# A change to a kernel

A Trainium2 kernel in raw Bass. Each change is traced through the code before it is run; then its result is given, and at the end why.

## The inputs

From the reference program:

~~~python
kernel_name = 'mk_adj_resnorm_d1_adj_r2_5f6a17'
_drawn_inputs = setup_inputs
def setup_inputs(seed: int=0):
    np.random.seed(seed)
    _w = jnp.asarray
    def _rec_inputs():
        import jax
        import jax.numpy as jnp
        _gk = jax.random.key(seed)
        x = -9.806e-05 + 1 * jax.random.normal(jax.random.fold_in(_gk, 1), (2048, 128), jnp.float32)
        _a = jax.random.bernoulli(jax.random.fold_in(_gk, 2), 0.00195312, (2048, 2048))
        _a = jnp.logical_or(_a, jnp.swapaxes(_a, -1, -2))
        _a = jnp.logical_or(_a, jnp.eye(2048, dtype=bool))
        _af = _a.astype(jnp.float32)
        _af = _af * jax.random.uniform(jax.random.fold_in(_gk, 3), (2048, 2048), jnp.float32, 0.05, 1)
        adj = _af
        return (x, adj)
    x, adj = _rec_inputs()
    def _L0_gnn_setup():
        import jax, jax.numpy as jnp
        import numpy as np
        N_NODE = 2048
        N_FEA_IN = 128
        N_FEA_OUT = 128
        key = jax.random.key(seed)
        k_x, k_a, k_w, k_att = jax.random.split(key, 4)
        stdv_w = 1.0 / np.sqrt(N_FEA_OUT)
        stdv_a = 1.0 / np.sqrt(2 * N_FEA_OUT)
        X = jax.random.normal(k_x, (N_NODE, N_FEA_IN), dtype=jnp.float32)
        A = jax.random.uniform(k_a, (N_NODE, N_NODE), dtype=jnp.float32)
        W = jax.random.uniform(k_w, (N_FEA_IN, N_FEA_OUT), minval=-stdv_w, maxval=stdv_w, dtype=jnp.float32)
        a = jax.random.uniform(k_att, (1, 2 * N_FEA_OUT), minval=-stdv_a, maxval=stdv_a, dtype=jnp.float32)
        return {'X': X, 'A': A, 'W': W, 'a': a}
    _L0_gnn_all = _L0_gnn_setup()
    _L0_gnn_in = {k: v for k, v in _L0_gnn_all.items() if k in ('W', 'a')}
    del _L0_gnn_all
    return {'x': x, 'adj': adj, 'L0_gnn_W': _L0_gnn_in['W'], 'L0_gnn_a': _L0_gnn_in['a']}
def setup_inputs(seed=0):
    import zlib
    import numpy as np
    out = dict(_drawn_inputs(seed))
    spreads = {}
    factors = {}
    for name, (base, spread) in spreads.items():
        noise = np.random.default_rng([zlib.crc32(name.encode()), seed]).standard_normal(out[name].shape)
        drawn = base * np.exp(spread * noise) if base else spread * noise
        out[name] = jnp.asarray(drawn.astype(out[name].dtype))
    for name, factor in factors.items():
        out[name] = (out[name] * factor).astype(out[name].dtype)
    return out
~~~

## The kernel

This version passes the check below. Parts that the changes do not touch are left out, as marked.

~~~python
import concourse.bass as bass
from concourse import mybir
from contextlib import ExitStack
import numpy as np
P = 128
W = 512
FEAT = 128
SLOPE = 0.01
EPS = 1e-5
NONE = 30000.0
TINY = 1e-18
NODES = 2048
NB = NODES // P
NS = 2 * NB - 1
BATCH = ((0, 8), (8, 16), (16, 20), (20, 24), (24, 28), (28, NS))
EARLY = 3
LOGS_AT = {2: 3, 5: 4, 9: 5}
EXPS_AT = {3: 3, 6: 4, 10: 5}
LOWS_AT = {3: 3, 7: 4, 11: 5}
WEIGHTS_AT = {1: 1, 4: 2, 8: 3}
CROW = 9
IDLE_FROM = 11
OWN_CASTS = 2
CAST_AT = ((1,), (2,), (3,), (4, 5), (6,), (7, 8), (9,), (10, 11), (12,), (13,), (14,), (15,))
LRING = 3
OWN = 11
LAG = 2
XG = 4
SUMS_AT = ((0,), (), (1,), (2,), (3,), (4, 5), (6,), (7, 8), (9,), (10, 11), (12,), (13,), (14,), (15,), (), ())
HALVED = NB - 1
LAST = 2 * NB + NB - HALVED
ITEMS = ([(t // NB, t % NB, 0, 2) for t in range(NB + HALVED)]
         + [(1, J, c, 1) for c in range(2) for J in range(HALVED, NB)])
FULL = NB + HALVED
PARTS = ((0, 4), (4, 4), (8, 4), (12, 2), (14, 2))
R = 128
R2 = 96
DSCALE = 8 * float(np.log(2.0))
def constants():
    q = np.arange(P)
    b = (q % 32) // NB
    cols = [np.where(b == 0, 1.0 - SLOPE, 0.0), np.where(b == 0, q % NB, -(q % NB)), 1.0 - b, -1.0 * b]
    rows = np.concatenate([np.arange(NB) + NB - 1.0, np.arange(NS) * 1.0, np.arange(NB) * P + P - 1.0, np.arange(NB) * P])
    cst = np.concatenate([np.stack(cols, 1), np.broadcast_to(rows, (P, rows.size))], 1).astype(np.float32)
    before = (q[:, None] < q[None, :]).astype(np.float32)
    ids = np.stack(np.broadcast_arrays(P * np.arange(NB)[None, :], q[:, None]), 2).astype(np.float32)
    return cst, before, ids
def graph_attention_layernorm(nc, xT, x, adjT, w, wT, a2, cst, before, ids, out):
    F32 = mybir.dt.float32
    F16 = mybir.dt.float16
    BF16 = mybir.dt.bfloat16
    I32 = mybir.dt.int32
    U32 = mybir.dt.uint32
    ALU = mybir.AluOpType
    ACT = mybir.ActivationFunctionType
    AX = mybir.AxisListType
    N = NODES
    NC = N // W
    H = N // 2
    NG = 3
    ctx = ExitStack()
    with ctx:
        def sb(name, shape, dt=F32):
            return ctx.enter_context(nc.sbuf_tensor(name, shape, dt))
        def sem(name):
            return ctx.enter_context(nc.semaphore(name))
        def dram(name, shape, dt=F32):
            return nc.dram_tensor(name, shape, dt, kind="Internal").ap()
        A = sb("A", [P, 2, NB, 2, H], F16)
        stage = sb("stage", [P, NG * H])
        rrow = sb("rrow", [P, N])
        crow = sb("crow", [P, N])
        D = sb("D", [P, 2, NS, P], F16)
# ... lines 74 to 78 left out
        E = sb("E", [P, NB, R], F16)
# ... lines 80 to 92 left out
        ident = sb("ident", [P, P])
        a2s = sb("a2s", [P, 2])
        split = sb("split", [P, 2, NB], U32)
# ... lines 96 to 112 left out
        xTs = tmp
        wTs = stage[:, N:N + FEAT]
        ws = stage[:, N + FEAT:N + 2 * FEAT]
        wa = stage[:, N + 2 * FEAT:N + 4 * FEAT].rearrange("p (i q) -> p i q", i=2)
        vals = xws[:, 0:5 * NB].bitcast(BF16).rearrange("p (i b v) -> p i b v", i=2, v=5)
        tri = xws[:, 640:640 + P]
# ... lines 119 to 125 left out
        left = xws[:, 968:968 + NB]
        rst = xws[0:NB, 512:512 + P]
        slot_hot = xws[0:NB, 480:480 + NS]
        rowtop = xws[0:1, 384:384 + P]
        counted = [stage[:, i * H:(i + 1) * H].bitcast(BF16) for i in range(2)]
        cmp3 = xws[:, 1024:1024 + NB * (NB - 1)].rearrange("p (j b) -> p j b", j=NB)
        spread = xws[:, 1536:1536 + NB * NB]
        onesr = xws[:, 1792:1792 + P]
        flags = [D[:, :, :, :].rearrange("p a s j -> p (a s j)")[:, i * N:(i + 1) * N].bitcast(BF16) for i in range(3)]
        lowhot = flags[0].rearrange("p (b j) -> p b j", b=NB)
        hot = flags[2][:, 0:NB * NB]
        hot3 = hot.rearrange("p (m j) -> p m j", m=NB)
        highhot = flags[2][:, NB * NB:2 * NB * NB].rearrange("p (b h) -> p b h", b=NB)
        moved = flags[1][:, 0:NB * 5 * NB].rearrange("p (b v h) -> p b v h", b=NB, v=5)
        ramp16 = wgt
        raw_late = [A[:, 1, b, :, :].rearrange("p a i -> p (a i)").bitcast(F32) for b in range(NB)]
        raw = raw_late + raw_late[1:] + [spare[:, :]]
        lz = [tmp[:, 0:H], tmp[:, H:N]]
        wx = [stage[:, 0:W]] + [zlate[:, :]] * 3
        xw_c = stage[:, N + FEAT:N + 2 * FEAT + 1]
        L_t = [stage[:, i * H:(i + 1) * H] for i in range(LRING)]
        BT = rrow
        Bn = crow[:, :].bitcast(F16).rearrange("p (b d f) -> p b d f", b=NB, d=2)
        B16 = D[:, :, :, :].rearrange("p a s j -> p (a s j)")[:, 0:2 * N].rearrange("p (b d f) -> p b d f", b=NB, d=2)
        HT = rrow
        xs = stage[:, 0:N]
        y = crow[:, :].rearrange("p (b f) -> p b f", b=NB)
        d_xw = dram("d_xw", [N, FEAT])
        d_b = dram("d_b", [N, 2 * FEAT], F16)
        def of_block(b):
            return (b // 3, b % 3 * (FEAT + 1)) if b < 12 else (5 + (b - 12) // 2, b % 2 * (FEAT + 1))
        ps = ctx.enter_context(nc.psum_tensor("ps", [P, 8, W], F32))
        num = [ps[:, c, :] for c in range(NC)]
        num2 = [ps[:, 2 * i:2 * i + 2, :].rearrange("p c w -> p (c w)") for i in range(2)]
        sum_bank = [2, 3, 6, 7]
        bt = [ps[:, NC + c, :] for c in range(NC)]
        names = """b_late warm_sb p_rst rst_sb slot_hot p_slot in_w in_x0 in_x1 in_x2 in_x3 in_ws in_c p_wa wa_sb p_row p_col r_even r_odd rcol_sb ccol_sb p_xw xw_sb xw_out
            const ramp flags flags_used flags_sum own vals_r vals_c pv where hots p_place perm_r perm_c rs_ready cs_ready thr hot p_pre top p_top rowtop cmax crow_t crow_sb
            slots_ready mask_ready hi_done hi_dve lo_dve e_zero e_hi e_ready p_sums sums_hi sums_sb
            m_ready e_exp v d_z d_exp d_lo bias_ready w_exp w_hi w_lo num_ready
            lz_ready sq_done ln_done sub_done exp_done att_ready bt_added bt_sb bt3_sb b_t b_sb bt0_sb b_t0 b0_sb b_out
            b_lo b_in0 b_in1 b_in2 b_in3 ht ht_sb h_t x_in var std y_ready stored""".split()
        names += [f"g{i}" for i in range(NB)] + [f"xws_in{i}" for i in range(NB // XG)]
        S = {n: sem(n) for n in names}
        block = ctx.enter_context(nc.Block())
        def wait_lo(engine, n):
            engine.wait_ge(S["lo_dve"], n + 1)
        def low_part(engine, n):
            h, b = divmod(n, NB)
            return engine.scalar_tensor_tensor(A[:, h, b, 1, :], raw[n], ecol[:, b:b + 1], A[:, h, b, 0, :], ALU.mult, ALU.subtract)
        def added_upto(t):
            return 2 * min(t, FULL) + max(0, t - FULL)
        def num_of(t):
            return num2[t % 2] if t < FULL else num[t % 4]
        def att_before(t):
            if t < FULL:
                return t - 1
            return FULL if t % 4 // 2 == (FULL - 1) % 2 else FULL - 1
        def wide(t):
            return W * ITEMS[t][3]
        def batch(i):
            s0, s1 = BATCH[i]
            z = zlate[:, 0:(s1 - s0) * P] if i >= 2 else tmp[:, i * H:(i + 1) * H]
            return (z, [D[:, d, s0:s1, :].rearrange("p s j -> p (s j)") for d in range(2)], s1)
        @block.sync
        def _(sp):
            sp.dma_start(wTs[:, :], wT).then_inc(S["in_w"], 16)
            sp.dma_start(a2s[:, :], a2).then_inc(S["in_w"], 16)
            for c in range(NC):
                sp.dma_start(xTs[:, c * W:(c + 1) * W], xT[:, c * W:(c + 1) * W]).then_inc(S[f"in_x{c}"], 16)
            sp.dma_start(ws[:, :], w).then_inc(S["in_ws"], 16)
            sp.dma_start(tri[:, :], before).then_inc(S["in_c"], 16)
            sp.dma_start(idt[:, :, :], ids).then_inc(S["in_c"], 16)
            sp.dma_start(cstt[:, :], cst).then_inc(S["in_c"], 16)
            sp.wait_ge(S["xw_sb"], 2)
            sp.dma_start(d_xw.rearrange("(b p) f -> p b f", p=P), stage[:, 0:N].rearrange("p (b f) -> p b f", b=NB)
                         ).then_inc(S["xw_out"], 16)
            sp.wait_ge(S["bt_added"], NB * NC)
            sp.dma_start(xs.rearrange("p (b f) -> p b f", b=NB), x.rearrange("(b p) f -> p b f", p=P)).then_inc(S["x_in"], 16)
            sp.wait_ge(S["b_out"], 16 * (NB - 2))
            sp.wait_ge(S["b_late"], 32)
            for g in range(4):
                sp.dma_start(B16[:, 4 * g:4 * g + 4, :, :].rearrange("p b d f -> p b (d f)"),
                             d_b.rearrange("(b p) f -> p b f", p=P)[:, 4 * g:4 * g + 4, :]).then_inc(S[f"b_in{g}"], 16)
            for i, (b, n) in enumerate(PARTS):
                sp.wait_ge(S["y_ready"], i + 1)
                sp.dma_start(out.rearrange("(b p) f -> p b f", p=P)[:, b:b + n, :], y[:, b:b + n, :]).then_inc(S["stored"], 16)
            sp.wait_ge(S["stored"], 16 * len(PARTS))
        @block.gpsimd
        def _(pool):
            nc.gpsimd.memset(ident[:, :], 1.0).then_inc(S["const"], 1)
            nc.gpsimd.memset(epst[:, 0:1], EPS).then_inc(S["const"], 1)
            nc.gpsimd.memset(epst[:, 1:2], TINY).then_inc(S["const"], 1)
# ... lines 219 to 227 left out
            nc.gpsimd.iota(ramp16[:, :], pattern=[[1, N]], base=0, channel_multiplier=0,
                           allow_small_or_imprecise_dtypes=True).then_inc(S["ramp"], 1)
            nc.gpsimd.memset(onesb[:, :], 1.0).then_inc(S["const"], 1)
            nc.gpsimd.memset(above[:, NB - 1:NB], 0.0).then_inc(S["where"], 1)
# ... lines 232 to 234 left out
            nc.gpsimd.tensor_scalar(less[:, :], tri[:, :], 1.0, None, ALU.subtract).then_inc(S["pv"], 1)
            nc.gpsimd.tensor_tensor(where, idt[:, :, 0], idt[:, :, 1], ALU.add).then_inc(S["where"], 1)
            def values(i, col, n, done):
                nc.gpsimd.tensor_scalar(vals[:, i, :, 0:2], idt[:, :, :], 1.0 if i else 2.0, None, ALU.mult).then_inc(S["pv"], 1)
                nc.gpsimd.tensor_copy(vals[:, i, :, 2], col[:, :]).then_inc(S["pv"], 1)
                pool.wait_ge(S["pv"], n + 2)
                nc.gpsimd.tensor_tensor(left, col[:, :], vals[:, i, :, 2], ALU.subtract).then_inc(S["pv"], 1)
                pool.wait_ge(S["pv"], n + 3)
                nc.gpsimd.tensor_copy(vals[:, i, :, 3], left).then_inc(S["pv"], 1)
                pool.wait_ge(S["pv"], n + 4)
                nc.gpsimd.tensor_tensor(left, left, vals[:, i, :, 3], ALU.subtract).then_inc(S["pv"], 1)
                pool.wait_ge(S["pv"], n + 5)
                nc.gpsimd.tensor_copy(vals[:, i, :, 4], left).then_inc(S[done], 1)
# ... lines 248 to 254 left out
            def fetch(n):
                h, b = divmod(n, NB)
                if NB <= n < 2 * NB - 1:
                    wait_lo(pool, b + 1)
                nc.gpsimd.indirect_dma_start(
                    out=raw[n], out_offset=None, in_=rows,
                    in_offset=bass.IndirectOffsetOnAxis(ap=perm[:, 0, h, b:b + 1], axis=0)).then_inc(S[f"g{b}"], 16)
            for n in range(NB):
                fetch(n)
            pool.wait_ge(S["perm_c"], 1)
            pool.wait_ge(S["xw_out"], 16)
            for b in range(NB):
                if b == NB - 1:
                    pool.wait_ge(S["slots_ready"], 1)
                fetch(NB + b)
                nc.gpsimd.indirect_dma_start(
                    out=xws[:, b * FEAT:(b + 1) * FEAT], out_offset=None, in_=d_xw,
                    in_offset=bass.IndirectOffsetOnAxis(ap=perm[:, 1, 2, b:b + 1], axis=0)).then_inc(S[f"xws_in{b // XG}"], 16)
            for b in range(NB):
                if b % 4 == 0 and b != 4:
                    pool.wait_ge(S["b_lo"], max(b // 4, 1))
                nc.gpsimd.indirect_dma_start(
                    out=d_b, out_offset=bass.IndirectOffsetOnAxis(ap=ranku[:, b:b + 1], axis=0),
                    in_=Bn[:, b, :, :].rearrange("p d f -> p (d f)"), in_offset=None).then_inc(S["b_out" if b < NB - 2 else "b_late"], 16)
        def h_sum(i):
            return bt[i % NC][:, 0:PARTS[i][1] * P]
        def h_back(i):
            return num[i % NC][:, 0:PARTS[i][1] * P]
        def transpose_back(pe, i):
            pe.wait_ge(S["ht_sb"], i + 1)
            if i >= NC:
                pe.wait_ge(S["var"], i - NC + 1)
            b0, n = PARTS[i]
            for b in range(n):
                mm = nc.tensor.transpose(h_back(i)[:, b * P:(b + 1) * P], HT[:, (b0 + b) * P:(b0 + b + 1) * P], ident[:, :])
            mm.then_inc(S["h_t"], 1)
        @block.tensor
        def _(pe):
            def keep_warm(count, bank):
                for _ in range(count):
                    nc.tensor.matmul(ps[:, bank, :], sums[:, 0:P], sums[:, 0:W], start=True, stop=True)
            pe.wait_ge(S["warm_sb"], 1)
            keep_warm(4, 5)
            pe.wait_ge(S["in_w"], 32)
            nc.tensor.matmul(bt[0][:, 0:2], wTs[:, :], a2s[:, :], start=True, stop=True).then_inc(S["p_wa"], 1)
            keep_warm(5, 5)
            pe.wait_ge(S["wa_sb"], 1)
            pe.wait_ge(S["const"], 4)
            def rows_of(c):
                pe.wait_ge(S[f"in_x{c}"], 16)
                nc.tensor.matmul(num[c], wa[:, 1, :], xTs[:, c * W:(c + 1) * W], start=True, stop=True).then_inc(S["p_row"], 1)
            def columns_of_r():
                for b in range(NB):
                    if b % 4 == 0:
                        h, c = divmod(b // 4, 2)
                        pe.wait_ge(S["r_odd"] if c else S["r_even"], h + 1)
                    mm = nc.tensor.transpose(bt[3][:, 32 * b:32 * b + 32], rrow[0:32, b * P:(b + 1) * P], ident[0:32, 0:32])
                mm.then_inc(S["p_col"], 1)
            def rows_of_xw_c(b):
                bank, o = of_block(b)
                return nc.tensor.matmul(ps[:, bank, o:o + FEAT + 1], xTs[:, b * P:(b + 1) * P], xw_c, start=True, stop=True)
            for c in range(NC):
                rows_of(c)
            columns_of_r()
            pe.wait_ge(S["const"], 5)
            pe.wait_ge(S["in_ws"], 16)
            for b in range(NB):
                fl = flags[b % 3]
                pe.wait_ge(S["flags"], b + 1)
                for kb in range(b, NB):
                    mm = nc.tensor.matmul(bt[0][:, kb:kb + 1], fl[:, kb * P:(kb + 1) * P], onesb[:, :],
                                          start=(b == 0 and kb == 0), stop=(b == NB - 1), skip_group_check=True)
                mm.then_inc(S["flags_used"], 1)
                if b < NB // 2:
                    rows_of_xw_c(2 * b)
                    mm = rows_of_xw_c(2 * b + 1)
                if b == NB // 2 - 1:
                    mm.then_inc(S["p_xw"], 1)
                if b == 13:
                    pe.wait_ge(S["top"], 1)
                    nc.tensor.transpose(bt[3][0:1, 0:P], top, ident[:, :]).then_inc(S["p_top"], 1)
            def place_sorted(i):
                for b in range(NB):
                    pe.wait_ge(S["hots"], i * NB + b + 1)
                    mm = nc.tensor.matmul(bt[1][:, 0:5 * NB], lowhot[:, b, :], moved[:, b, :, :].rearrange("p v h -> p (v h)"),
                                          start=(b == 0), stop=(b == NB - 1))
                mm.then_inc(S["p_place"], 1)
            pe.wait_ge(S["xw_sb"], 2)
            place_sorted(0)
            pe.wait_ge(S["rowtop"], 1)
            pe.wait_ge(S["pv"], 3)
            nc.tensor.matmul(bt[2][:, NB * NB:NB * NB + 1], onesr[0:1, :], rowtop[0:1, 0:1], start=True, stop=True).then_inc(S["cmax"], 1)
            pe.wait_ge(S["rs_ready"], 1)
            nc.tensor.matmul(bt[0][:, 0:NB], onesr[0:1, :], rs[0:1, :], start=True, stop=True).then_inc(S["thr"], 1)
            nc.tensor.transpose(num[0][0:NB, 0:P], rs[:, :], ident[:, :]).then_inc(S["p_rst"], 1)
            pe.wait_ge(S["hot"], 1)
            nc.tensor.matmul(bt[2][:, 0:NB * NB], less[:, :], hot[:, :], start=True, stop=True)
            nc.tensor.matmul(bt[3][:, 0:NB * NB], ones16[:, :], hot[:, :], start=True, stop=True).then_inc(S["p_pre"], 1)
            keep_warm(10, 2)
            place_sorted(1)
            keep_warm(4, 2)
            pe.wait_ge(S["cs_ready"], 1)
            for b in range(NB):
                mm = nc.tensor.matmul(bt[b // 4][:, (b % 4) * P:(b % 4 + 1) * P], cs[:, b:b + 1].to_broadcast([P, P]),
                                      ident[:, :], start=True, stop=True)
            mm.then_inc(S["crow_t"], 1)
            pe.wait_ge(S["slot_hot"], 1)
            pe.wait_ge(S["rst_sb"], 1)
            nc.tensor.matmul(num[1][:, 0:NS], rst, slot_hot, start=True, stop=True).then_inc(S["p_slot"], 1)
            pe.wait_ge(S["e_hi"], 3)
            pe.wait_ge(S["e_ready"], 1)
            def add_sums(n):
                h, b = divmod(n, NB)
                wait_lo(pe, n)
                for c in range(2):
                    bank = sum_bank[2 * h + c]
                    nc.tensor.matmul(ps[0:R, bank, :], E[:, b, :], A[:, h, b, 0, c * W:(c + 1) * W],
                                     start=(b == 0), stop=False, skip_group_check=True)
                    mm = nc.tensor.matmul(ps[0:R2, bank, :], E[:, b, 0:R2], A[:, h, b, 1, c * W:(c + 1) * W],
                                          start=False, stop=(b == NB - 1), skip_group_check=True)
                if b == NB - 1:
                    mm.then_inc(S["p_sums"], 1)
            for n in range(NB):
                add_sums(n)
# ... lines 379 to 384 left out
            HW = W // 2
            def add_num(t):
# ... lines 387 to 393 left out
                if h == 0 and J % 4 == 0:
                    pe.wait_ge(S["w_lo"], J // 4 + 1)
                if h == 0 and J % 4 == 1:
                    pe.wait_ge(S["d_lo"], 3 + J // 4)
                if t >= 2:
                    pe.wait_ge(S["att_ready"], att_before(t))
                for c in cols:
                    o = h * H + c * W
                    nc.tensor.matmul(num[bank + c][:, 0:HW], wgt[0:R, J * P:(J + 1) * P], sums[0:R, o:o + HW],
                                     start=True, stop=False, skip_group_check=True)
                with pe.Fori(lo, hi1) as k:
                    slot = J + (NB - 1) - k
                    for d, a in ((0, 0), (0, 1), (1, 0)):
                        for c in cols:
                            nc.tensor.matmul(num[bank + c], D[:, d, bass.ds(slot, 1), :], A[:, h, bass.ds(k, 1), a, c * W:(c + 1) * W],
                                             start=False, stop=False, skip_group_check=True)
                for c in cols:
                    o = h * H + c * W + HW
                    mm = nc.tensor.matmul(num[bank + c][:, HW:W], wgt[0:R, J * P:(J + 1) * P], sums[0:R, o:o + HW],
                                          start=False, stop=True, skip_group_check=True)
                mm.then_inc(S["num_ready"], 1)
            def add_bt(t):
                h, J, c0, nc_ = ITEMS[t]
                if h == 0 and J % XG == 0:
                    pe.wait_ge(S[f"xws_in{J // XG}"], 16 * XG)
                pe.wait_ge(S["att_ready"], t + 1)
                for c in range(c0, c0 + nc_):
                    nc.tensor.matmul(bt[2 * h + c], xws[:, J * FEAT:(J + 1) * FEAT], L_t[t % LRING][:, (c - c0) * W:(c - c0 + 1) * W],
                                     start=(J == 0), stop=(J == NB - 1)).then_inc(S["bt_added"], 1)
            def transpose_b(c, to):
                for b in range(4 * c, 4 * c + 4):
                    mm = nc.tensor.transpose(ps[:, to, (b % 4) * P:(b % 4 + 1) * P], BT[:, b * P:(b + 1) * P], ident[:, :])
                return mm
            for t in range(LAST):
                add_num(t)
                if t < NB:
                    for b in SUMS_AT[t]:
                        add_sums(NB + b)
                if t >= LAG:
                    add_bt(t - LAG)
                if t == NB + LAG + 2:
                    pe.wait_ge(S["bt0_sb"], 1)
                    transpose_b(0, NC)
                    transpose_b(1, NC + 1).then_inc(S["b_t0"], 1)
            add_bt(LAST - 2)
            pe.wait_ge(S["b_lo"], 1)
            pe.wait_ge(S["bt_sb"], 1)
            transpose_b(2, NC).then_inc(S["b_t"], 1)
            add_bt(LAST - 1)
            pe.wait_ge(S["bt3_sb"], 1)
            transpose_b(3, NC + 1).then_inc(S["b_t"], 1)
            pe.wait_ge(S["b_out"], 16 * (NB - 2))
            keep_warm(18, 2)
            for p, (b0, n) in enumerate(PARTS):
                c, o = b0 // 4, b0 % 4 * P
                for k in range(NB):
                    if p == 0 and k % 4 == 0:
                        pe.wait_ge(S[f"b_in{k // 4}"], 16)
                    if p and k == 5:
                        transpose_back(pe, p - 1)
                    for i, (d, a) in enumerate(((0, 0), (0, 1), (1, 0))):
                        mm = nc.tensor.matmul(h_sum(p), B16[:, k, d, :], A[:, c // 2, k, a, c % 2 * W + o:c % 2 * W + o + n * P],
                                              start=(k == 0 and i == 0), stop=(k == NB - 1 and i == 2))
                mm.then_inc(S["ht"], 1)
            transpose_back(pe, len(PARTS) - 1)
        @block.scalar
        def _(act):
            nc.scalar.preload_act_table_set("natural_log_exp_and_others")
            for c in (0, 2):
                act.wait_ge(S["p_row"], c + 1)
                nc.scalar.copy(rrow[:, c * W:(c + 1) * W], num[c]).then_inc(S["r_even"], 1)
            for b in range(OWN):
                act.wait_ge(S["flags"], b + 1)
                if b >= 2:
                    act.wait_ge(S["flags_sum"], b - 1)
                nc.scalar.activation(counted[b % 2][:, b * P:N], flags[b % 3][:, b * P:N], ACT.Copy, accum_out=above[:, b:b + 1]
                                     ).then_inc(S["flags_sum"], 1)
            act.wait_ge(S["ccol_sb"], 1)
            act.wait_ge(S["flags_sum"], OWN)
            for n, k, o, bank in ((4, 3, 0, 0), (2, 2, 12, 5)):
                nc.scalar.copy(stage[:, o * FEAT:(o + n * k) * FEAT].rearrange("p (c k f) -> p c k f", c=n, k=k),
                               ps[:, bank:bank + n, 0:k * (FEAT + 1)].rearrange("p c (k f) -> p c k f", k=k)[:, :, :, 0:FEAT]
                               ).then_inc(S["xw_sb"], 1)
            act.wait_ge(S["p_rst"], 1)
            nc.scalar.mul(rst, num[0][0:NB, 0:P], 1.0 - SLOPE).then_inc(S["rst_sb"], 1)
            act.wait_ge(S["m_ready"], 1)
            nc.scalar.activation(eexp, rs[:, :], ACT.Exp, bias=sc[:, 0:1], scale=1.0 - SLOPE).then_inc(S["e_exp"], 1)
            nc.scalar.activation(ecol[:, :], rs[:, :], ACT.Exp, bias=sc[:, 1:2], scale=SLOPE).then_inc(S["e_exp"], 1)
            act.wait_ge(S["e_zero"], 4)
# ... lines 483 to 488 left out
            def weights(g):
                if g:
                    act.wait_ge(S["d_lo"], g + 2)
                for j in range(4):
                    J = 4 * g + j
                    nc.scalar.activation(wx[g][:, j * P:(j + 1) * P], crow[:, J * P:(J + 1) * P], ACT.Exp, bias=wbias[:, J:J + 1],
                                         scale=cstt[:, 0:1]).then_inc(S["w_exp"], 1)
                act.wait_ge(S["w_exp"], 4 * (g + 1))
                nc.scalar.copy(wgt[:, g * W:(g + 1) * W], wx[g]).then_inc(S["w_hi"], 1)
            def high_part(n):
                act.wait_ge(S[f"g{n}"], 16)
                nc.scalar.activation(A[:, 0, n, 0, :], raw[n], ACT.Copy, scale=ecol[:, n:n + 1]).then_inc(S["hi_done"], 1)
            for n in range(CROW + 1):
                high_part(n)
            act.wait_ge(S["crow_t"], 1)
            nc.scalar.copy(crow[:, :], ps[:, 4:8, :].rearrange("p c w -> p (c w)")).then_inc(S["crow_sb"], 1)
            act.wait_ge(S["crow_sb"], 1)
            act.wait_ge(S["slots_ready"], 1)
# ... lines 507 to 509 left out
            def den_logs(i):
                z, _, s1 = batch(i)
                if i > 2:
                    act.wait_ge(S["w_lo"], i - 1)
                for s in range(BATCH[i][0], s1):
                    o = (s - BATCH[i][0]) * P
                    nc.scalar.activation(z[:, o:o + P], crow[:, bass.ds(jc[s], P)], ACT.Relu, bias=rslot[:, s:s + 1],
                                         scale=1.0 - SLOPE).then_inc(S["d_z"], 1)
            def den_exps(i):
                z, (hi16, _), s1 = batch(i)
                act.wait_ge(S["d_z"], s1)
                nc.scalar.activation(hi16, z, ACT.Exp, bias=sc[:, 5:6])
                nc.scalar.activation(z, z, ACT.Exp, bias=sc[:, 5:6]).then_inc(S["d_exp"], 1)
# ... lines 523 to 533 left out
            def split_sums(c):
                act.wait_ge(S["p_sums"], c // 2 + 1)
                nc.scalar.copy(sums[0:R, c * W:(c + 1) * W], ps[0:R, sum_bank[c], :]).then_inc(S["sums_hi"], 1)
            def leaky_row(t):
                h, J, c0, _ = ITEMS[t]
                if t >= 2:
                    act.wait_ge(S["sub_done"], t - 1)
                o = h * H + c0 * W
                nc.scalar.activation(lz[t % 2][:, 0:wide(t)], rrow[:, o:o + wide(t)], ACT.Relu, bias=c99[:, J:J + 1], scale=1.0 - SLOPE
                                     ).then_inc(S["lz_ready"], 1)
            for c in range(2):
# ... lines 545 to 551 left out
            def b_out(c):
                act.wait_ge(S["b_t"], c - 1)
                nc.scalar.copy(Bn[:, 4 * c:4 * c + 4, 0, :], bt[c - 2].rearrange("p (b f) -> p b f", f=FEAT)).then_inc(S["b_sb"], 1)
            for t in range(LAST):
                J = ITEMS[t][1]
                L = L_t[t % LRING][:, 0:wide(t)]
# ... lines 558 to 563 left out
                if t == NB - 2:
                    for c in (2, 3):
                        split_sums(c)
                if t == NB + LAG + 3:
                    act.wait_ge(S["d_z"], NS)
                    act.wait_ge(S["w_exp"], NB)
                    act.wait_ge(S["b_t0"], 1)
                    nc.scalar.copy(Bn[:, 0:NB // 2, 0, :], ps[:, NC:NC + 2, :].rearrange("p c (b f) -> p (c b) f", f=FEAT)).then_inc(S["b0_sb"], 1)
                if t + 1 < LAST:
                    leaky_row(t + 1)
                act.wait_ge(S["sub_done"], t + 1)
                nc.scalar.activation(L, L, ACT.Exp, bias=sc[:, 4:5]).then_inc(S["exp_done"], 1)
                if t in WEIGHTS_AT:
                    weights(WEIGHTS_AT[t])
                if t in LOGS_AT:
                    den_logs(LOGS_AT[t])
                if t in EXPS_AT:
                    den_exps(EXPS_AT[t])
            b_out(2)
            act.wait_ge(S["lz_ready"], LAST)
            act.wait_ge(S["bt_added"], 4 * NB)
            nc.scalar.copy(BT[:, 3 * W:N], bt[3]).then_inc(S["bt3_sb"], 1)
            b_out(3)
            for i, (b, n) in enumerate(PARTS):
                act.wait_ge(S["ht"], i + 1)
                nc.scalar.copy(HT[:, b * P:(b + n) * P], h_sum(i)).then_inc(S["ht_sb"], 1)
                act.wait_ge(S["var"], i + 1)
                nc.scalar.activation(rstd[:, b:b + n], mv[:, b:b + n, 1], ACT.Sqrt, bias=epst[:, 0:1]).then_inc(S["std"], 1)
        @block.vector
        def _(dve):
            chain = [0]
            def link(ins):
                chain[0] += 1
                ins.then_inc(S["v"], 1)
                dve.wait_ge(S["v"], chain[0])
            V = nc.vector
            V.memset(sums[:, 0:W], 0.0).then_inc(S["warm_sb"], 1)
            dve.wait_ge(S["p_wa"], 1)
            V.tensor_copy(wa[:, :, :], bt[0][:, 0:2].unsqueeze(2).to_broadcast([P, 2, P])).then_inc(S["wa_sb"], 1)
            for c in (1, 3):
                dve.wait_ge(S["p_row"], c + 1)
                V.tensor_copy(rrow[:, c * W:(c + 1) * W], num[c]).then_inc(S["r_odd"], 1)
            def rank_step(b):
                if b >= 3:
                    dve.wait_ge(S["flags_used"], b - 2)
                    dve.wait_ge(S["flags_sum"], min(b - 2, OWN))
                fl = flags[b % 3]
                v = rcol[:, b:b + 1]
                m = (b + 1) * P
                if b < OWN:
                    V.tensor_scalar(fl[:, m:N], rrow[:, m:N], v, None, ALU.is_gt)
                    V.scalar_tensor_tensor(fl[:, b * P:m], rrow[:, b * P:m], v, tri[:, :], ALU.is_gt, ALU.mult
                                           ).then_inc(S["flags"], 1)
                    return
                if m < N:
                    V.tensor_scalar(fl[:, m:N], rrow[:, m:N], v, 0.0, ALU.is_gt, ALU.add, accum_out=above[:, b:b + 1]
                                    ).then_inc(S["own"], 1)
                V.scalar_tensor_tensor(fl[:, b * P:m], rrow[:, b * P:m], v, tri[:, :], ALU.is_gt, ALU.mult,
                                       accum_out=inside[:, b:b + 1]).then_inc(S["flags"], 1)
            def mark_places(i, at):
                V.tensor_scalar(split[:, 1, :], at, P - 1, None, ALU.bitwise_and)
                link(V.tensor_scalar(split[:, 0, :], at, 7, None, ALU.logical_shift_right))
                V.tensor_copy(place[:, 1, :], split[:, 1, :])
                link(V.tensor_tensor(highhot, split[:, 0, :].unsqueeze(2).to_broadcast([P, NB, NB]),
                                     ramp16[:, 0:NB].unsqueeze(1).to_broadcast([P, NB, NB]), ALU.is_equal))
                dve.wait_ge(S["vals_c" if i else "vals_r"], 1)
                V.tensor_tensor(moved, highhot.unsqueeze(2).to_broadcast([P, NB, 5, NB]),
                                vals[:, i, :, :].unsqueeze(3).to_broadcast([P, NB, 5, NB]), ALU.mult)
                for b in range(NB):
                    V.tensor_scalar(lowhot[:, b, :], ramp16[:, 0:P], place[:, 1, b:b + 1], None, ALU.is_equal
                                    ).then_inc(S["hots"], 1)
            def fetch_places(i, out_col, done, ready):
                dve.wait_ge(S["p_place"], i + 1)
                s5 = bt[1][:, 0:5 * NB].rearrange("p (v b) -> p v b", v=5)
                number = s5[:, 0:2, :].rearrange("p v b -> p b v")
                if i == 0:
                    with nc.allow_low_precision(reason="whole numbers below 2 ** 12"):
                        link(V.tensor_reduce(perm[:, 0, 0, :], number, AX.X, ALU.add))
                    V.tensor_scalar(perm[:, 0, 1, :], perm[:, 0, 0, :], 1.0, None, ALU.add).then_inc(S[done], 1)
                else:
                    with nc.allow_low_precision(reason="whole numbers below 2 ** 12"):
                        V.tensor_reduce(perm[:, 1, 2, :], number, AX.X, ALU.add).then_inc(S[done], 1)
                V.tensor_reduce(out_col[:, :], s5[:, 2:5, :].rearrange("p v b -> p b v"), AX.X, ALU.add).then_inc(S[ready], 1)
                dve.wait_ge(S[ready], 1)
            dve.wait_ge(S["p_col"], 1)
            V.tensor_copy(rcol[:, :], bt[3][:, 0:W:W // NB]).then_inc(S["rcol_sb"], 1)
            dve.wait_ge(S["rcol_sb"], 1)
            dve.wait_ge(S["r_even"], 2)
# ... lines 652 to 673 left out
            dve.wait_ge(S["p_top"], 1)
            V.tensor_reduce(rowtop[0:1, 0:1], bt[3][0:1, 0:P], AX.X, ALU.max).then_inc(S["rowtop"], 1)
            fetch_places(0, rs, "perm_r", "rs_ready")
            dve.wait_ge(S["thr"], 1)
# ... lines 678 to 699 left out
            def scales():
                rmax = sc[:, 7:8]
                link(V.tensor_tensor(sc[:, 2:3], rmax, sc[:, 2:3], ALU.add))
                link(V.tensor_scalar(sc[:, 3:4], sc[:, 2:3], 1.0 - SLOPE, 0.0, ALU.mult, ALU.max))
                V.tensor_scalar(sc[:, 4:5], sc[:, 3:4], -1.0, None, ALU.mult)
                link(V.tensor_scalar(sc[:, 5:6], sc[:, 3:4], -1.0, DSCALE, ALU.mult, ALU.add))
                link(V.scalar_tensor_tensor(sc[:, 6:7], rmax, cstt[:, 0:1], sc[:, 5:6], ALU.mult, ALU.add))
# ... lines 707 to 736 left out
            def slot_values():
                dve.wait_ge(S["p_slot"], 1)
                V.tensor_copy(rslot[:, :], num[1][:, 0:NS]).then_inc(S["slots_ready"], 1)
            def den_halves(i):
                z, (hi16, lo16), _ = batch(i)
                dve.wait_ge(S["d_exp"], i + 1)
                V.tensor_tensor(lo16, z, hi16, ALU.subtract).then_inc(S["d_lo"], 1)
            def residual(n):
                if n < NB - OWN_CASTS:
                    dve.wait_ge(S["hi_done"], n + 1)
                else:
                    dve.wait_ge(S["hi_dve"], n - NB + OWN_CASTS + 1)
                low_part(V, n).then_inc(S["lo_dve"], 1)
            def high_part(n):
                h, b = divmod(n, NB)
                dve.wait_ge(S[f"g{b}"], 16 * (h + 1))
                if h:
                    wait_lo(dve, n - 1)
                V.tensor_scalar(A[:, h, b, 0, :], raw[n], ecol[:, b:b + 1], None, ALU.mult).then_inc(S["hi_dve"], 1)
# ... lines 756 to 759 left out
            def weights_low(g):
                dve.wait_ge(S["w_hi"], g + 1)
                V.tensor_tensor(wgt[64:R2, g * W:(g + 1) * W], wx[g][64:R2, :], wgt[64:R2, g * W:(g + 1) * W], ALU.subtract
                                ).then_inc(S["w_lo"], 1)
# ... lines 764 to 775 left out
            def split_sums(c):
                dve.wait_ge(S["sums_hi"], c + 1)
                V.tensor_tensor(sums[32:64, c * W:(c + 1) * W], ps[32:64, sum_bank[c], :], sums[32:64, c * W:(c + 1) * W],
                                ALU.subtract).then_inc(S["sums_sb"], 1)
            for c in range(2):
# ... lines 781 to 784 left out
            def b_low(c):
                dve.wait_ge(S["b_sb"], c - 1)
                V.tensor_tensor(Bn[:, 4 * c:4 * c + 4, 1, :], bt[c - 2].rearrange("p (b f) -> p b f", f=FEAT), Bn[:, 4 * c:4 * c + 4, 0, :],
                                ALU.subtract).then_inc(S["b_lo"], 1)
            def bt_back(c):
                dve.wait_ge(S["bt_added"], added_upto(FULL + (NB - HALVED) * (c - 1)))
                V.tensor_copy(BT[:, c * W:(c + 1) * W], bt[c]).then_inc(S["bt_sb"], 1)
            for t in range(LAST):
                h, J = ITEMS[t][0:2]
                L = L_t[t % LRING][:, 0:wide(t)]
# ... lines 795 to 800 left out
                if t - 1 in WEIGHTS_AT:
                    weights_low(WEIGHTS_AT[t - 1])
                if 1 <= t <= len(CAST_AT):
                    residual(NB + CAST_AT[t - 1][-1])
                if t == LAST - 1:
                    bt_back(2)
                dve.wait_ge(S["exp_done"], t + 1)
                V.scalar_tensor_tensor(L, num_of(t), 1.0 / 256, L, ALU.mult, ALU.mult).then_inc(S["att_ready"], 1)
                if t == NB + LAG:
                    dve.wait_ge(S["bt_added"], 2 * NB)
                    V.tensor_copy(BT[:, 0:H], ps[:, NC:NC + 2, :].rearrange("p c w -> p (c w)")).then_inc(S["bt0_sb"], 1)
                if t == NB + LAG + 3:
                    dve.wait_ge(S["b0_sb"], 1)
                    V.tensor_tensor(Bn[:, 0:NB // 2, 1, :], ps[:, NC:NC + 2, :].rearrange("p c (b f) -> p (c b) f", f=FEAT),
                                    Bn[:, 0:NB // 2, 0, :], ALU.subtract).then_inc(S["b_lo"], 1)
                if t in LOWS_AT:
                    den_halves(LOWS_AT[t])
                if t < len(CAST_AT):
                    for b in CAST_AT[t]:
                        if b > CAST_AT[t][0]:
                            residual(NB + b - 1)
                        high_part(NB + b)
            b_low(2)
            b_low(3)
            dve.wait_ge(S["x_in"], 16)
            dve.wait_ge(S["b_out"], 16 * (NB - 2))
            dve.wait_ge(S["b_late"], 32)
            for p, (b0, n) in enumerate(PARTS):
                dve.wait_ge(S["h_t"], p + 1)
                blocks = range(b0, b0 + n)
                yp = y[:, b0:b0 + n, :].rearrange("p b f -> p (b f)")
                link(V.tensor_tensor(yp, xs[:, b0 * P:(b0 + n) * P], h_back(p), ALU.add))
                for b in blocks:
                    i = V.bn_stats(stats[:, b, :], y[:, b, :])
                link(i)
                for b in blocks:
                    i = V.bn_aggr(mv[:, b, :], stats[:, b, :])
                i.then_inc(S["var"], 1)
                dve.wait_ge(S["std"], p + 1)
                link(V.reciprocal(rstd[:, b0:b0 + n], rstd[:, b0:b0 + n]))
                for b in blocks:
                    i = V.tensor_scalar(y[:, b, :], y[:, b, :], mv[:, b, 0:1], rstd[:, b:b + 1], ALU.subtract, ALU.mult)
                i.then_inc(S["y_ready"], 1)
def kernel(x, adj, L0_gnn_W, L0_gnn_a):
    import concourse.bacc as bacc
    from concourse.bass_utils import run_bass_kernel_spmd
    x, w, a = np.asarray(x), np.asarray(L0_gnn_W), np.asarray(L0_gnn_a)
    cst, before, ids = constants()
    arrays = {
        "xT": np.ascontiguousarray(x.T),
        "x": np.ascontiguousarray(x),
        "adjT": np.ascontiguousarray(np.asarray(adj).T),
        "w": np.ascontiguousarray(w),
        "wT": np.ascontiguousarray(w.T),
        "a2": np.ascontiguousarray(a.reshape(2, FEAT).T),
        "cst": np.ascontiguousarray(cst),
        "before": before,
        "ids": np.ascontiguousarray(ids),
    }
    nc = bacc.Bacc("TRN2", target_bir_lowering=False, num_devices=1)
    args = [nc.dram_tensor(n, v.shape, mybir.dt.from_np(v.dtype), kind="ExternalInput").ap() for n, v in arrays.items()]
    args.append(nc.dram_tensor("out", x.shape, mybir.dt.float32, kind="ExternalOutput").ap())
    graph_attention_layernorm(nc, *args)
    r = run_bass_kernel_spmd(nc, [arrays], core_ids=[0])
    return r.results[0]["out"]
~~~

## The check

Each version is built for the chip and then run in the instruction-level simulator with its race detector on. The run must end, and the outputs must be finite and agree with the reference within bounds. A version can fail by a data race, a semaphore race, a deadlock, NaN or inf, wrong values, a read of memory that it has not written, or a refusal by the build. The simulator fills memory that was never written with NaN and refuses most reads of bytes that still belong to an earlier tile.

## Change 1, to the kernel above

~~~diff
--- before.py
+++ after.py
@@ -32,7 +32,7 @@
 ITEMS = ([(t // NB, t % NB, 0, 2) for t in range(NB + HALVED)]
          + [(1, J, c, 1) for c in range(2) for J in range(HALVED, NB)])
 FULL = NB + HALVED
-PARTS = ((0, 4), (4, 4), (8, 4), (12, 2), (14, 2))
+PARTS = ((0, 4), (4, 4), (8, 4), (12, 2), (14, 1), (15, 1))
 R = 128
 R2 = 96
 DSCALE = 8 * float(np.log(2.0))
@@ -147,7 +147,6 @@
         BT = rrow
         Bn = crow[:, :].bitcast(F16).rearrange("p (b d f) -> p b d f", b=NB, d=2)
         B16 = D[:, :, :, :].rearrange("p a s j -> p (a s j)")[:, 0:2 * N].rearrange("p (b d f) -> p b d f", b=NB, d=2)
-        HT = rrow
         xs = stage[:, 0:N]
         y = crow[:, :].rearrange("p (b f) -> p b f", b=NB)
         d_xw = dram("d_xw", [N, FEAT])
@@ -164,7 +163,7 @@
             slots_ready mask_ready hi_done hi_dve lo_dve e_zero e_hi e_ready p_sums sums_hi sums_sb
             m_ready e_exp v d_z d_exp d_lo bias_ready w_exp w_hi w_lo num_ready
             lz_ready sq_done ln_done sub_done exp_done att_ready bt_added bt_sb bt3_sb b_t b_sb bt0_sb b_t0 b0_sb b_out
-            b_lo b_in0 b_in1 b_in2 b_in3 ht ht_sb h_t x_in var std y_ready stored""".split()
+            b_lo b_in0 b_in1 b_in2 b_in3 h x_in var std y_ready stored""".split()
         names += [f"g{i}" for i in range(NB)] + [f"xws_in{i}" for i in range(NB // XG)]
         S = {n: sem(n) for n in names}
         block = ctx.enter_context(nc.Block())
@@ -276,18 +275,14 @@
                 nc.gpsimd.indirect_dma_start(
                     out=d_b, out_offset=bass.IndirectOffsetOnAxis(ap=ranku[:, b:b + 1], axis=0),
                     in_=Bn[:, b, :, :].rearrange("p d f -> p (d f)"), in_offset=None).then_inc(S["b_out" if b < NB - 2 else "b_late"], 16)
-        def h_sum(i):
-            return bt[i % NC][:, 0:PARTS[i][1] * P]
-        def h_back(i):
-            return num[i % NC][:, 0:PARTS[i][1] * P]
-        def transpose_back(pe, i):
-            pe.wait_ge(S["ht_sb"], i + 1)
-            if i >= NC:
-                pe.wait_ge(S["var"], i - NC + 1)
-            b0, n = PARTS[i]
-            for b in range(n):
-                mm = nc.tensor.transpose(h_back(i)[:, b * P:(b + 1) * P], HT[:, (b0 + b) * P:(b0 + b + 1) * P], ident[:, :])
-            mm.then_inc(S["h_t"], 1)
+        def h_block(b):
+            if b == NB - 1:
+                return ps[:, 0, 0:2 * P]
+            return ps[:, b // 2, b % 2 * 2 * P:(b % 2 + 1) * 2 * P]
+        def h_sums(b0, n, d):
+            if n == 1:
+                return h_block(b0)[:, d * P:(d + 1) * P]
+            return ps[:, b0 // 2:(b0 + n) // 2, :].rearrange("p c (i d f) -> p (c i) d f", i=2, d=2)[:, :, d, :]
         @block.tensor
         def _(pe):
             def keep_warm(count, bank):
@@ -444,18 +439,24 @@
             transpose_b(3, NC + 1).then_inc(S["b_t"], 1)
             pe.wait_ge(S["b_out"], 16 * (NB - 2))
             keep_warm(18, 2)
-            for p, (b0, n) in enumerate(PARTS):
-                c, o = b0 // 4, b0 % 4 * P
-                for k in range(NB):
-                    if p == 0 and k % 4 == 0:
-                        pe.wait_ge(S[f"b_in{k // 4}"], 16)
-                    if p and k == 5:
-                        transpose_back(pe, p - 1)
-                    for i, (d, a) in enumerate(((0, 0), (0, 1), (1, 0))):
-                        mm = nc.tensor.matmul(h_sum(p), B16[:, k, d, :], A[:, c // 2, k, a, c % 2 * W + o:c % 2 * W + o + n * P],
-                                              start=(k == 0 and i == 0), stop=(k == NB - 1 and i == 2))
-                mm.then_inc(S["ht"], 1)
-            transpose_back(pe, len(PARTS) - 1)
+            firsts = (*range(0, NB, 2), NB - 1)
+            lasts = (*range(1, NB, 2), NB - 2)
+            def add_h(i, k):
+                c, o = i // 4, i % 4 * P
+                nc.tensor.matmul(h_block(i), A[:, c // 2, k, 0, c % 2 * W + o:c % 2 * W + o + P], B16[:, k, :, :].rearrange("p d f -> p (d f)"),
+                                 start=(k == 0 and i in firsts), stop=False, skip_group_check=True)
+                return nc.tensor.matmul(h_block(i)[:, 0:P], A[:, c // 2, k, 1, c % 2 * W + o:c % 2 * W + o + P], B16[:, k, 0, :],
+                                        start=False, stop=(k == NB - 1 and i in lasts), skip_group_check=True)
+            for b0, n in PARTS:
+                for k0 in range(0, NB, 4 if b0 == 0 else NB):
+                    if b0 == 0:
+                        pe.wait_ge(S[f"b_in{k0 // 4}"], 16)
+                    for i in range(b0, b0 + n):
+                        if i == NB - 1:
+                            pe.wait_ge(S["var"], 1)
+                        for k in range(k0, k0 + (4 if b0 == 0 else NB)):
+                            mm = add_h(i, k)
+                mm.then_inc(S["h"], 1)
         @block.scalar
         def _(act):
             nc.scalar.preload_act_table_set("natural_log_exp_and_others")
@@ -585,8 +586,6 @@
             nc.scalar.copy(BT[:, 3 * W:N], bt[3]).then_inc(S["bt3_sb"], 1)
             b_out(3)
             for i, (b, n) in enumerate(PARTS):
-                act.wait_ge(S["ht"], i + 1)
-                nc.scalar.copy(HT[:, b * P:(b + n) * P], h_sum(i)).then_inc(S["ht_sb"], 1)
                 act.wait_ge(S["var"], i + 1)
                 nc.scalar.activation(rstd[:, b:b + n], mv[:, b:b + n, 1], ACT.Sqrt, bias=epst[:, 0:1]).then_inc(S["std"], 1)
         @block.vector
@@ -826,10 +825,11 @@
             dve.wait_ge(S["b_out"], 16 * (NB - 2))
             dve.wait_ge(S["b_late"], 32)
             for p, (b0, n) in enumerate(PARTS):
-                dve.wait_ge(S["h_t"], p + 1)
+                dve.wait_ge(S["h"], p + 1)
                 blocks = range(b0, b0 + n)
-                yp = y[:, b0:b0 + n, :].rearrange("p b f -> p (b f)")
-                link(V.tensor_tensor(yp, xs[:, b0 * P:(b0 + n) * P], h_back(p), ALU.add))
+                link(V.tensor_tensor(y[:, b0:b0 + n, :], xs[:, b0 * P:(b0 + n) * P].rearrange("p (b f) -> p b f", f=FEAT),
+                                     h_sums(b0, n, 0), ALU.add))
+                link(V.tensor_tensor(y[:, b0:b0 + n, :], y[:, b0:b0 + n, :], h_sums(b0, n, 1), ALU.add))
                 for b in blocks:
                     i = V.bn_stats(stats[:, b, :], y[:, b, :])
                 link(i)
~~~

### Trace

**Step 1. Hunks.**
- `PARTS`: the last pair (14, 2) becomes (14, 1), (15, 1), so there are six parts. It sets loops on sync, tensor, scalar and vector, and the `stored` total.
- `HT = rrow` is removed, with its use of `rrow`.
- Semaphores `ht`, `ht_sb` and `h_t` go; `h` comes.
- `h_sum`, `h_back` and `transpose_back` go; `h_block` and `h_sums` come, over all 8 banks of `ps`.
- Tensor tail: A is now stationary and B16 moving, with flags from `firsts` and `lasts`, and a wait on `var` for block 15.
- Scalar tail: the copy into HT goes, with its `ht` wait.
- Vector tail: it waits on `h`; two adds replace one.

**Step 2. PARTS and the counters.** Sync waits `y_ready` 1 to 6 and stores blocks 0-3, 4-7, 8-11, 12-13, 14, 15; `stored` ends at 96 = 16 * 6. Vector raises `var` and `y_ready` once per part, and scalar raises `std` once per part, so each reaches 6. `mm.then_inc(S["h"], 1)` sits outside the `k0` loop, so part 0 with its four `k0` trips still increments once. `h` reaches 6, against waits of 1 to 6.

**Step 3. Removed names.** The printed users of `ht`, `ht_sb`, `h_t` and `HT` are all in removed lines. Scalar now enters the tail loop with `wait_ge(S["var"], 1)`, which covers what it reads, `mv`. It reads no PSUM there any more. `rrow` keeps BT with no later writer. Closed.

**Step 4. Is the product the same?** The old form was B16ᵀ·A, giving [feature, node], copied and transposed back. Now `lhsT` = `A[:, c // 2, k, 0, ...]`, [128, 128], and `rhs` = `B16[:, k, :, :]`, [128, 256]. The output is [node, (d f)]. For i = 6: c = 1, h = 0, columns 512 + 256 = 768 to 895 of half 0, nodes 768-895, which is block 6. For i = 15: c = 3, h = 1, columns 512 + 384 = 896 to 1023, nodes 1920-2047. Columns 0:128 collect A_hi·B_hi + A_lo·B_hi, and 128:256 collect A_hi·B_lo. Vector adds both, so the same three products are summed. The output is 256 fp32 columns, 1 KiB, within one bank.

**Step 5. Zero regions.** The Trainium skill's PSUM page says a starting matmul clears the bits of the whole bank in its quadrants, and a later one without the flag overwrites where the bit is clear. Do two blocks sharing a bank spoil each other?
- Part 0, k0 = 0: block 0, k = 0 starts, clears bank 0 and sets bits of columns 0-255. Its low matmul adds at 0-127. After k = 3, block 1, k = 0 has no start; bits 256-511 are clear, so it overwrites. Its low matmul then adds at 256-383. Block 2 starts bank 1 and block 3 follows it. At k0 = 4 block 0 has no start and adds.
- Part 1: block 4 starts bank 2 and runs k = 0..15, then block 5 takes the other half.
- Block 14 starts bank 7. Block 15 is in `firsts` and starts bank 0 at columns 0-255.

No start falls in the middle of a neighbour's open sum. Old contents, including those of `keep_warm(18, 2)` in bank 2, are overwritten.

**Step 6. Stop flags.** `lasts` is 1, 3, ..., 15 and 14. Bank 0 stops with block 1 at k = 15, after block 0's last matmul. Bank 7 stops with block 14, and the second use of bank 0 with block 15. Each read follows a stop in its bank. The stop covers only some columns, but the skill says the last flag has no effect on the chip, and the groups carry `skip_group_check=True`.

**Step 7. Earlier readers of the banks now written.** Previously the first sum went to bank 4; now banks 0 and 1 come first.
- Banks 0-3: vector reads `num_of(t)` up to t = LAST - 1 and raises `att_ready`. `add_bt(LAST - 1)` waits `att_ready` >= LAST, before these matmuls. Closed.
- Banks 4, 5: read by scalar `b_out(2)`, `b_out(3)` and vector `b_low(2)`, `b_low(3)`. Pool's scatter for b = 12 waits `b_lo` >= 3, which is the third increment, by `b_low(3)`. Tensor waits `b_out` >= 224 = 16 * 14, all scatters up to 13. Scalar's reads precede via `b_sb`. Closed.
- Bank 6: `bt_back(2)` raises `bt_sb`, awaited before `transpose_b(2, NC)`.
- Bank 7: scalar copies `bt[3]` and raises `bt3_sb`, awaited before `transpose_b(3, NC + 1)`.

**Step 8. Collisions between parts.** Vector's reads by part: banks 0-1, 2-3, 4-5, 6, 7, 0. Tensor moves ahead without waiting: while vector reads 0-1, tensor writes 2 to 7, always beyond the part signalled. The only reuse is block 15 in bank 0. Its guard `pe.wait_ge(S["var"], 1)` needs part 0's last `bn_aggr`. That follows `link(i)` on the stats and the two linked adds, so both reads of banks 0-1 have finished. Part 5's read waits `h` >= 6.

Could that wait hang? `var` = 1 needs only `h` >= 1, `x_in`, `b_out` and `b_late`, none of which depends on block 15. It does not.

**Step 9. B16 and A reads.** Part 0 waits `b_in0` to `b_in3` at k0 = 0, 4, 8, 12, before reading k0..k0+3. Later parts follow on the same queue, after all four waits. A's low parts were awaited by `add_sums`. Sync loads B16 over D only after `b_out` and `b_late`, which follow `add_num`'s last reads through `b_lo`.

**Step 10. Vector operands.** For n = 4, b0 = 4: `ps[:, 2:4, :]` rearranges to (c i) with step 256, count 4, then d, f; slicing d gives [128, 4, 128]. For b0 = 12, n = 2: `ps[:, 6:7, :]` gives [128, 2, 128]. y and the reshaped xs match. Each add has one PSUM input and one SBUF input, so the second PSUM input that reads as zeros does not arise. The in-place add names identical elements in and out, and `link` separates it from the first add and from `bn_stats`.

For n = 1, `h_block(b0)[:, d * P:(d + 1) * P]` is [128, 128], while y and xs are [128, 1, 128]. Is this refused? Element counts and order agree, and the extra dimension has size one. The printed matmuls mix such a unit dimension with a 2-D output, but that is another builder. The Trainium skill does not say how the vector builder compares shapes. The point stays open as a small risk.

**Step 11. y against Bn.** y overlays Bn in `crow`. Vector still waits `b_out` 224 and `b_late` 32 before writing, so the scatters have finished reading. Sync reads y only after `y_ready`. `xs` is written under `x_in`, awaited beforehand.

**Step 12. Left-out lines.** Part of `add_num` and the staircase are not shown; the change does not touch them.

**Step 13. Weighing.** No ordering or value fault was found. The riskiest new access is block 15's overwrite of bank 0, closed by `pe.wait_ge(S["var"], 1)`. Next is the sharing of a bank by two sums, closed by `start=(k == 0 and i in firsts)`. The remaining doubt is the unit dimension of the one-block parts at build. The forecast is a pass.

Verdict before the run: it passes the check (chance of passing: 86 in 100).

### Result

The version passed the check. It also gave the right result on a Trainium2 chip.

## Why change 1 passed

A near version failed with a data race:

~~~text
PsumBankConflict: PSUM bank conflict (core 0): DVE READ(ps) and the earlier PE WRITE(ps) both use PSUM bank 7, partitions 0-31, and nothing orders them: the earlier instruction is PE instruction #1498 and engine DVE is only synchronized with PE instructions through #1477.
Prior Instruction I-4011 :  PE Matmult out=[dt.float32@ps_set+3840:[[4096, 128], [1, 256]]] in=[dt.float16@D_set+2560:[[7936, 128], [1, 256]], dt.float16@A_set+54144:[[65536, 128], [1, 128]]] start_tensor_calc=False stop_tensor_calc=False tile_size=(128, 128) tile_position=(0, 0) 
[cut]
~~~

From that version to this one:

~~~diff
--- before.py
+++ after.py
@@ -277,10 +277,11 @@
                     in_=Bn[:, b, :, :].rearrange("p d f -> p (d f)"), in_offset=None).then_inc(S["b_out" if b < NB - 2 else "b_late"], 16)
         def h_block(b):
-            return ps[:, b // 2 % 8, b % 2 * 2 * P:(b % 2 + 1) * 2 * P]
+            if b == NB - 1:
+                return ps[:, 0, 0:2 * P]
+            return ps[:, b // 2, b % 2 * 2 * P:(b % 2 + 1) * 2 * P]
         def h_sums(b0, n, d):
             if n == 1:
                 return h_block(b0)[:, d * P:(d + 1) * P]
-            bank = b0 // 2 % 8
-            return ps[:, bank:bank + n // 2, :].rearrange("p c (i d f) -> p (c i) d f", i=2, d=2)[:, :, d, :]
+            return ps[:, b0 // 2:(b0 + n) // 2, :].rearrange("p c (i d f) -> p (c i) d f", i=2, d=2)[:, :, d, :]
         @block.tensor
         def _(pe):
@@ -439,10 +440,12 @@
             pe.wait_ge(S["b_out"], 16 * (NB - 2))
             keep_warm(18, 2)
+            firsts = (*range(0, NB, 2), NB - 1)
+            lasts = (*range(1, NB, 2), NB - 2)
             def add_h(i, k):
                 c, o = i // 4, i % 4 * P
                 nc.tensor.matmul(h_block(i), A[:, c // 2, k, 0, c % 2 * W + o:c % 2 * W + o + P], B16[:, k, :, :].rearrange("p d f -> p (d f)"),
-                                 start=(k == 0 and i % 2 == 0), stop=False, skip_group_check=True)
+                                 start=(k == 0 and i in firsts), stop=False, skip_group_check=True)
                 return nc.tensor.matmul(h_block(i)[:, 0:P], A[:, c // 2, k, 1, c % 2 * W + o:c % 2 * W + o + P], B16[:, k, 0, :],
-                                        start=False, stop=(k == NB - 1 and i % 2 == 1), skip_group_check=True)
+                                        start=False, stop=(k == NB - 1 and i in lasts), skip_group_check=True)
             for b0, n in PARTS:
                 for k0 in range(0, NB, 4 if b0 == 0 else NB):
@@ -450,4 +453,6 @@
                         pe.wait_ge(S[f"b_in{k0 // 4}"], 16)
                     for i in range(b0, b0 + n):
+                        if i == NB - 1:
+                            pe.wait_ge(S["var"], 1)
                         for k in range(k0, k0 + (4 if b0 == 0 else NB)):
                             mm = add_h(i, k)
~~~

The place most easily broken is the last block's bank. Apart from block 15's wait on `var`, tensor does not wait for vector between parts, so it may write only banks that vector is not reading. Eight banks hold sixteen blocks in pairs, and blocks 14 and 15 are now separate parts.

In the near version `b // 2 % 8` gave both blocks bank 7. The message shows it: `ps_set+3840` is 7 * 512 + 256, block 15's half, written from B16 and A. The vector read is likely part 4's add through `h_sums`. It was ordered only through PE #1477, while the write is #1498. Disjoint columns do not help. The Trainium skill's PSUM page gives the deciding rule: two engines collide by bank and 32-partition quadrant. The message applies it.

Here `return ps[:, 0, 0:2 * P]` moves block 15 to bank 0, and `pe.wait_ge(S["var"], 1)` holds it until part 0's `bn_aggr`, which follows both linked reads of banks 0 and 1. Vector then reads banks 6 and 7 for parts 3 and 4 while tensor writes bank 0. `firsts` makes block 15 clear bank 0's bits, which the blocks of part 0 had set; `lasts` closes bank 7 with block 14. Bank 0 without the wait, or without the new start, was not run.

The trace in hindsight. The forecast was right. Step 8 decided it: vector reads banks 0-1, 2-3, 4-5, 6, 7, 0, and the only reused bank is guarded by `var` >= 1. Step 5 closed the shared zero regions. Step 10 left open whether the vector builder takes a [128, 128] PSUM view beside [128, 1, 128] operands; the simulator pass shows that it does, and the right result on the chip agrees. Step 12 named the left-out part of `add_num` and rested nothing on it.

To carry over. When a PSUM part is split so that one engine can read its first block while TensorE fills the next, check that the two blocks lie in different banks. If a bank is reused instead, check for a wait on its last reader and for a new start flag.
